# A change to a kernel

A Trainium2 kernel in raw Bass. Each change is traced through the code before it is run; then its result is given, and at the end why.

## The inputs

From the reference program:

~~~python
kernel_name = 'mk_gps_d2_gnn_r32_fb1e00'
~~~

The reference program's inputs, by name, type and shape:

~~~text
x: float32 [625, 512]
src: int32 [10000]
dst: int32 [10000]
L0_gnn_t0: float32 [1]
L0_gnn_mw1_0: float32 [512, 1024]
L0_gnn_mb1_0: float32 [1024]
L0_gnn_mlg_0: float32 [1024]
L0_gnn_mlb_0: float32 [1024]
L0_gnn_mw2_0: float32 [1024, 512]
L0_gnn_mb2_0: float32 [512]
L0_gnn_t1: float32 [1]
L0_gnn_mw1_1: float32 [512, 1024]
L0_gnn_mb1_1: float32 [1024]
L0_gnn_mlg_1: float32 [1024]
L0_gnn_mlb_1: float32 [1024]
L0_gnn_mw2_1: float32 [1024, 512]
L0_gnn_mb2_1: float32 [512]
L0_gnn_t2: float32 [1]
L0_gnn_mw1_2: float32 [512, 1024]
L0_gnn_mb1_2: float32 [1024]
L0_gnn_mlg_2: float32 [1024]
L0_gnn_mlb_2: float32 [1024]
L0_gnn_mw2_2: float32 [1024, 512]
L0_gnn_mb2_2: float32 [512]
L0_gnn_lng_1: float32 [512]
L0_gnn_lnb_1: float32 [512]
L0_gnn_lng_2: float32 [512]
L0_gnn_lnb_2: float32 [512]
L0_gnn_cw: float32 [1536, 512]
L0_gnn_cb: float32 [512]
L0_mix_qkv_w: float32 [512, 1536]
L0_mix_qkv_b: float32 [1536]
L0_mix_ln_g: float32 [512]
L0_mix_ln_b: float32 [512]
L0_mix_out_w: float32 [512, 512]
L0_mix_out_b: float32 [512]
L0_ffn_Wg: float32 [512, 8]
L0_ffn_W1: float32 [8, 512, 64]
L0_ffn_b1: float32 [8, 64]
L0_ffn_W2: float32 [8, 64, 512]
L0_ffn_b2: float32 [8, 512]
L1_gnn_W_e: float32 [8, 512, 64]
L1_gnn_W_r: float32 [8, 512, 64]
L1_gnn_a: float32 [8, 320]
L1_mix_W_qkv: float32 [1536, 512]
L1_mix_b_qkv: float32 [1536]
L1_mix_W_out: float32 [512, 512]
L1_mix_b_out: float32 [512]
L1_ffn_Wg: float32 [512, 8]
L1_ffn_bg: float32 [8]
L1_ffn_W1: float32 [8, 512, 64]
L1_ffn_b1: float32 [8, 64]
L1_ffn_W2: float32 [8, 64, 512]
L1_ffn_b2: float32 [8, 512]
L1_ffn_Ws1: float32 [512, 64]
L1_ffn_bs1: float32 [64]
L1_ffn_Ws2: float32 [64, 512]
L1_ffn_bs2: float32 [512]
~~~

## The kernel

This version passes the check below. Parts that the changes do not touch are left out, as marked.

~~~python
from contextlib import ExitStack
import concourse.bass as bass
from concourse import mybir
F32 = mybir.dt.float32
F16 = mybir.dt.float16
F32R = mybir.dt.float32r
I32 = mybir.dt.int32
U32 = mybir.dt.uint32
ALU = mybir.AluOpType
ACT = mybir.ActivationFunctionType
AX_X = mybir.AxisListType.X
RMAX = bass.bass_isa.ReduceOp.max
N, E, D = 625, 10000, 512
P = 125
NT = N // P
ET = E // P
KC = D // 128
HID = 2 * D
HC = HID // 128
H, HD = 8, 64
LAYERS = 3
ONE_HOTS = 8
GATHERS = 4
TABLE = D + 2 * H
HEADROOM = 64.0
ARENA = 40500
HALF = 2 * ((N + 3) // 4)
PACK = 4096.0
CHUNKS = [(0, 3), (3, 6), (6, 10)]
LAG = 3
NO_EDGE = -1e30
LN_EPS = 1e-5
PI = 3.141592653589793
WX = D + HD + H
WIDE = 96
WP = D + WIDE
HW = 4 * WIDE
ROWS = [("mb1_0", HID), ("mb1_1", HID), ("mb1_2", HID), ("mb2_0", D), ("mb2_1", D), ("mb2_2", D),
# ... lines 39 to 41 left out
COLS = [("mlg_0", HC), ("mlb_0", HC), ("mlg_1", HC), ("mlb_1", HC), ("mlg_2", HC), ("mlb_2", HC),
        ("ln_g", KC), ("ln_b", KC), ("q_b", KC), ("k_b", KC), ("a_prd", KC), ("a_difT", KC)]
def offsets(parts):
    at, out = 0, {}
    for name, n in parts:
        out[name] = (at, n)
        at += n
    return out, at
ROW_AT, ROW_LEN = offsets(ROWS)
COL_AT, COL_LEN = offsets(COLS)
# ... lines 52 to 90 left out
def lagged(*steps):
    out = []
    for i in range(NT + len(steps) - 1):
        for n, step in enumerate(steps):
            if 0 <= i - n < NT:
                out += step(i - n) or []
    return out
class PsumRing:
    SLOTS = 4
    def __init__(self, psum, filled, emptied):
        self.psum, self.filled_sem, self.emptied_sem = psum, filled, emptied
        self.place, self.nth, count = {}, [], {"act": 0, "dve": 0}
        for k, (name, who) in enumerate(psum_jobs()):
            count[who] += 1
            self.place[name] = k
            self.nth.append((who, count[who]))
    def slot(self, name):
        return self.psum[self.place[name] % self.SLOTS]
    def claim(self, pe, name):
        k = self.place[name]
        if k >= self.SLOTS:
            who, n = self.nth[k - self.SLOTS]
            pe.wait_ge(self.emptied_sem[who], n)
        return self.slot(name)
    def filled(self, last_matmul):
        last_matmul.then_inc(self.filled_sem, 1)
    def wait_filled(self, eng, name):
        eng.wait_ge(self.filled_sem, self.place[name] + 1)
        return self.slot(name)
    def emptied(self, last_read, name):
        last_read.then_inc(self.emptied_sem[self.nth[self.place[name]][0]], 1)
    def wait_emptied(self, eng, name):
        who, n = self.nth[self.place[name]]
        eng.wait_ge(self.emptied_sem[who], n)
class Steps:
    def __init__(self, eng, sem):
        self.eng, self.sem, self.n = eng, sem, 0
    def did(self, ins):
        ins.then_inc(self.sem, 1)
        self.n += 1
        return self.n
    def wait(self, n=None):
        self.eng.wait_ge(self.sem, self.n if n is None else n)
def build_gps(nc, a, out):
    with ExitStack() as ctx:
        with nc.sbuf_tensor("arena", [128, ARENA], F32) as arena:
            pass
        rounded = {}
        for at, end, name in ((0, 13824, None), (13824, 18944, "ex_low"), (18944, 29184, None),
                              (29184, 34304, "high_0"), (34304, 39424, "high_1"),
                              (39424, ARENA, None)):
            rounded[name] = ctx.enter_context(
                nc.sbuf_tensor(name or f"beneath_{at}", [128, end - at], F32R))
        def sb(name, shape, dt=F32):
            return ctx.enter_context(nc.sbuf_tensor(name, shape, dt))
        signals = {}
        def sig(name):
            if name not in signals:
                signals[name] = ctx.enter_context(nc.semaphore(name))
            return signals[name]
        ps = ctx.enter_context(nc.psum_tensor("ps", [128, 4096], F32))
        ring = PsumRing([ps[:, 1024 * s:1024 * (s + 1)] for s in range(4)], sig("psum_filled"),
                        {"act": sig("scalar_emptied"), "dve": sig("vector_emptied")})
        table = nc.dram_tensor("table", (N, TABLE), F32, kind="Internal").ap()
        pairs = nc.dram_tensor("pairs", (N * N, H), F32, kind="Internal").ap()
# ... lines 156 to 163 left out
        tcol = sb("tcol", [128, LAYERS])
# ... lines 165 to 167 left out
        xn = sb("xn", [P, NT, D])
        xnT = sb("xnT", [128, KC, N])
        def view(at, *shape, parts=128):
            n = 1
            for s in shape:
                n *= s
            v = arena[0:parts, at:at + n]
            if len(shape) == 2:
                v = v.rearrange("p (a b) -> p a b", a=shape[0])
            if len(shape) == 3:
                v = v.rearrange("p (a b c) -> p a b c", a=shape[0], b=shape[1])
            return v
        def sm(k, *shape, parts=P):
            n = 1
            for s in shape:
                n *= s
            v = small[0:parts, 64 * k:64 * k + n]
            return v.rearrange("p (a b) -> p a b", a=shape[0]) if len(shape) == 2 else v
        def col(name, k, lo=0, hi=128):
            at = COL_AT[name][0] + k
            return cols[lo:hi, at:at + 1]
        def row(name, parts=P, lo=0, n=None):
            at, full = ROW_AT[name]
            n = n or full
            return a["rows"][at + lo:at + lo + n].partition_broadcast(parts)
# ... lines 193 to 200 left out
        ex = view(13824, NT, D, parts=P)
        exm = view(16384, NT, D, parts=P)
# ... lines 203 to 211 left out
        high = [high_0, high_1, high_1]
        ex_low, exm_low = low[:, 0], low[:, 1]
# ... lines 214 to 230 left out
        kv = view(11776, H * (HD + 1) + WIDE - HD - 1)
        qk = view(18944, NT, 2 * D, parts=P)
        kf = qk
        th = view(24064, NT, 2 * D, parts=P)
        qf = view(29184, NT, 2 * D, parts=P)
        q2 = view(34304, NT, D, parts=P)
        va = view(36864, NT * H * (HD + 1) + WIDE - HD - 1, parts=P)
        k3 = xn[:, :, :]
# ... lines 239 to 271 left out
        DT = N * H
        pt = [view(18916 + DT * s, DT, parts=P) for s in range(2)]
        S = view(28916, H, N, parts=P)
# ... lines 275 to 284 left out
        nrm2 = small[0:P, 256:336]
        rn = small[0:P, 336:416]
        tn = small[0:P, 416:496]
        pw = small[0:P, 496:536].rearrange("p (i h) -> p i h", i=NT)
        zt = small[0:P, 536:541]
# ... lines 290 to 292 left out
        minus_half = small[0:P, 960:1024]
# ... lines 294 to 305 left out
        def four_to_bank(k):
            return 512 * (k // 4) + P * (k % 4)
        block = ctx.enter_context(nc.Block())
        @block.sync
        def _(sp):
            def load(dst, src, name):
                sp.dma_start(dst, src).then_inc(sig(name), 16)
            def w(name):
                return a[name].rearrange("(k p) n -> p k n", p=128)
# ... lines 315 to 349 left out
            load(f0w1, w("f0_w1"), "f0_loaded")
            ring.wait_emptied(sp, ("num", LAYERS - 1, KC - 1))
            load(f0b1r, row("f0_b1"), "f0_loaded")
            ring.wait_emptied(sp, ("y", LAYERS - 1, NT - 1))
# ... lines 354 to 383 left out
        def _(pool):
# ... lines 385 to 394 left out
            pool.iota(io8, pattern=[[1, H]], base=0, channel_multiplier=0,
                      allow_small_or_imprecise_dtypes=True).then_inc(sig("ones_ready"), 1)
            st.did(pool.memset(minus_half, -0.5))
            st.wait()
            seen = [0]
            def rsqrt_ln(n=1):
                for _ in range(n):
                    i = seen[0] % NT
                    seen[0] += 1
                    pool.wait_ge(sig("variance_ready"), seen[0])
                    pool.tensor_tensor(rstd[:, i:i + 1], mv[:, i, 1:2], minus_half[:, 0:1],
                                       ALU.pow).then_inc(sig("rstd_ready"), 1)
            def largest_exponent(l):
                pool.wait_ge(sig("zmax_ready"), l + 1)
                pool.partition_all_reduce(zall, zmax, 128, RMAX).then_inc(sig("zall_ready"), 1)
            def leave_exm_low(l):
                for i in range(NT):
                    pool.wait_ge(sig("exm_high"), NT * l + i + 1)
                    pool.tensor_tensor(exm_low[:, i, :], exm[:, i, :],
                                       high[l][:, 1, i, :].bitcast(F32), ALU.subtract)\
                        .then_inc(sig("exm_low_ready"), 1)
            rsqrt_ln(NT)
            largest_exponent(0)
            leave_exm_low(0)
            pool.wait_ge(sig("square_sums"), NT)
            pool.tensor_tensor(rn, nrm2, minus_half[:, 0:1].to_broadcast([P, 80]),
                               ALU.pow).then_inc(sig("rnorm_ready"), 1)
            pool.wait_ge(sig("k_abs"), NT)
            st.did(pool.tensor_tensor(k3, k3, qk[:, :, D:2 * D], ALU.mult))
            st.wait()
            pool.tensor_tensor(k3, k3, qk[:, :, D:2 * D], ALU.mult).then_inc(sig("k_cubed"), 1)
            rsqrt_ln(NT)
            for l in range(LAYERS):
                lagged(lambda i: rsqrt_ln(), lambda i: None, lambda i: rsqrt_ln() if l else None)
                if l + 1 < LAYERS:
                    largest_exponent(l + 1)
                    leave_exm_low(l + 1)
            rsqrt_ln(2 * NT)
            pool.wait_ge(sig("table_stored"), 16 * NT)
            pool.wait_ge(sig("pairs_filled"), 16 * NT)
            def gather(k):
                pool.indirect_dma_start(
                    out=gs[:, k, :], out_offset=None, in_=table,
                    in_offset=bass.IndirectOffsetOnAxis(ap=ix[:, 3 * k:3 * k + 1], axis=0)
                ).then_inc(sig(f"gathered_{k}"), 16)
                pool.indirect_dma_start(
                    out=gd[:, k, :], out_offset=None, in_=table,
                    in_offset=bass.IndirectOffsetOnAxis(ap=ix[:, 3 * k + 1:3 * k + 2], axis=0)
                ).then_inc(sig(f"gathered_{k}"), 16)
            def scatter(k):
                pool.indirect_dma_start(
                    out=pairs, out_offset=bass.IndirectOffsetOnAxis(
                        ap=ix[:, 3 * k + 2:3 * k + 3], axis=0),
                    in_=sc[:, k, :], in_offset=None).then_inc(sig("scattered"), 16)
            for k in range(GATHERS):
                pool.wait_ge(sig("indices_ready"), k + 1)
                gather(k)
            def gather_and_scatter(it, k):
                pool.wait_ge(sig("indices_ready"), it * GATHERS + k + 1)
                pool.sem_inc(sig("gathers_begun"), 1)
                gather(k)
                pool.wait_ge(sig("scores_ready"), it * GATHERS + (k - GATHERS + 1))
                if not (isinstance(it, int) and it == 1 and k == 0):
                    pool.wait_ge(sig("scattered"), it * (16 * GATHERS) + 16 * (k - GATHERS))
                pool.sem_inc(sig("scatters_begun"), 1)
                scatter(k)
# ... lines 461 to 476 left out
        def _(pe):
            mm = pe.matmul
            def turn(name, src_of, widths, at_of=None):
                slot = ring.claim(pe, name)
                for k, n in enumerate(widths):
                    at = at_of(k)
                    src = src_of(k)
                    rows = src.shape[0]
                    last = pe.transpose(slot[0:n, at:at + rows], src, ident[0:rows, 0:rows])
                ring.filled(last)
            def product(slot, m, lhsT_of, rhs_of, ks, n, extra=None):
                for lo in range(0, n, 512):
                    hi = min(lo + 512, n)
                    for k in range(ks):
                        last = mm(slot[0:m, lo:hi], lhsT_of(k), rhs_of(k)[:, lo:hi],
                                  start=(k == 0), stop=(k == ks - 1))
                return last
            def nodes(t, i):
                return lambda k: t[:, k, P * i:P * (i + 1)]
# ... lines 496 to 512 left out
            def turn_xn(n):
                for i in range(NT):
                    pe.wait_ge(sig("xn_ready"), NT * n + i + 1)
                    turn(("xnT", n, i), lambda k: xn[:, i, 128 * k:128 * (k + 1)], [128] * KC,
                         four_to_bank)
# ... lines 518 to 526 left out
            def head_at(h):
                return 512 * (h // 4) + WIDE * (h % 4)
            def mix0():
# ... lines 530 to 540 left out
                def turn_q(i):
                    pe.wait_ge(sig("qf_ready"), i + 1)
                    turn(("qfT", i), lambda k: qf[:, i, 128 * k:128 * (k + 1)], [128] * H,
                         four_to_bank)
                def attend(i):
                    slot = ring.claim(pe, ("mo", i))
                    ring.wait_emptied(pe, ("kv",))
                    ring.wait_emptied(pe, ("qfT", i))
                    for h in range(H):
                        at = head_at(h)
                        last = mm(slot[0:P, at:at + WIDE], qfT[:, i % 2, P * h:P * (h + 1)],
                                  kv[:, (HD + 1) * h:(HD + 1) * h + WIDE], start=True, stop=True,
                                  skip_group_check=True)
                    ring.filled(last)
                def turn_out(i):
                    pe.wait_ge(sig("mo_ready"), i + 1)
                    turn(("moT", i), lambda k: mo[:, i % 2, 128 * k:128 * (k + 1)], [128] * KC,
                         four_to_bank)
                def project(i):
                    slot = ring.claim(pe, ("mw", i))
                    ring.wait_emptied(pe, ("moT", i))
                    ring.filled(product(slot, P, lambda k: moT[:, i % 2, P * k:P * (k + 1)],
                                        lambda k: wo[:, k, :], KC, D))
                lagged(turn_q, attend, turn_out, project)
            for l in range(LAYERS):
                if l == 0:
                    pe.wait_ge(sig("counts_ready"), 1)
                pe.wait_ge(sig("ex_low_ready"), NT * (l + 1))
                pe.wait_ge(sig("exm_low_ready"), NT * (l + 1))
                for j in range(KC):
# ... lines 571 to 586 left out
                def widen(i):
                    slot = ring.claim(pe, ("u", l, i))
                    ring.filled(product(slot, P, nodes(hT, i), lambda k: w1[:, k, :], KC, HID))
                def turn_hidden(i):
                    pe.wait_ge(sig("u_normed"), NT * l + i + 1)
                    turn(("gT", l, i), lambda k: u[:, i % 2, 128 * k:128 * (k + 1)], [128] * HC,
                         four_to_bank)
                def narrow(i):
                    slot = ring.claim(pe, ("y", l, i))
                    if i == 0:
                        pe.wait_ge(sig("w2_loaded"), 16 * (l + 1))
                    ring.wait_emptied(pe, ("gT", l, i))
                    ring.filled(product(slot, P, nodes(gT, i), lambda k: w2[:, k, :], HC, D))
# ... lines 600 to 618 left out
            def turn_f0(i):
                pe.wait_ge(sig("fg_ready"), i + 1)
                turn(("f0T", i), lambda k: fg1[:, i, 128 * k:128 * (k + 1)], [128] * KC,
                     four_to_bank)
            def out_f0(i):
                slot = ring.claim(pe, ("f0o", i))
                ring.wait_emptied(pe, ("f0T", i))
                for k in range(KC):
                    mm(slot[0:P, 0:D], fT[:, i % 2, P * k:P * (k + 1)], f0w2[:, k, :],
                       start=(k == 0), stop=False)
                ring.filled(mm(slot[0:P, 0:D], twos[:, :], f0b2, start=False, stop=True))
# ... lines 630 to 702 left out
            KX = HD + H + 1
            def turn_f1(i):
                pe.wait_ge(sig("g1_ready"), i + 1)
                turn(("f1T", i), lambda k: g1[:, i, 128 * k:min(128 * (k + 1), WX + 1)],
                     [128] * KC + [KX], four_to_bank)
            def out_f1(i):
                slot = ring.claim(pe, ("f1o", i))
                ring.wait_emptied(pe, ("f1T", i))
                for k in range(KC):
                    mm(slot[0:P, 0:D], g1T[:, i % 2, P * k:P * (k + 1)], f1w2[:, k, :],
                       start=(k == 0), stop=False)
                ring.filled(mm(slot[0:P, 0:D], g1T[0:KX, i % 2, 512:512 + P], f1w3,
                               start=False, stop=True))
            lagged(turn_f1, out_f1)
        @block.scalar
        def _(act):
            st = Steps(act, sig("scalar_step"))
            def copy(dst, src):
                return act.activation(dst, src, ACT.Copy)
            def empty_turned(name, dst, n, k=KC):
                slot = ring.wait_filled(act, name)
                ring.emptied(copy(dst, slot[0:128, 0:k * P].rearrange("p (k n) -> p k n", k=k)),
                             name)
            def xn_turned(n):
                for i in range(NT):
                    empty_turned(("xnT", n, i), xnT[:, :, P * i:P * (i + 1)], P)
            def exponentials(l):
                act.wait_ge(sig("zneg_ready"), l + 1)
                for i in range(NT):
                    act.activation(high[l][:, 0, i, :], ex[:, i, :], ACT.Exp,
                                   bias=zneg[0:P, :]).then_inc(sig("ex_high"), 1)
                    act.wait_ge(sig("ex_high"), NT * l + i + 1)
                    act.activation(ex[:, i, :], ex[:, i, :], ACT.Exp, bias=zneg[0:P, :])\
                       .then_inc(sig("ex_ready"), 1)
                for i in range(NT):
                    act.wait_ge(sig("exm_ready"), NT * l + i + 1)
                    act.activation(high[l][:, 1, i, :], exm[:, i, :], ACT.Copy)\
                       .then_inc(sig("exm_high"), 1)
            def copy_counts(n):
                act.wait_ge(sig("one_hots_used"), CHUNKS[n][1] * ONE_HOTS)
                if n:
                    act.wait_ge(sig("unpacked"), n)
                act.activation(raw, ps[0:P, 0:512 * NT].rearrange("p (i n) -> p i n", i=NT)
                               [:, :, 0:HALF], ACT.Copy).then_inc(sig("raw_copied"), 1)
            copy_counts(0)
            exponentials(0)
            copy_counts(1)
            copy_counts(2)
            xn_turned(0)
            for i in range(NT):
                ring.wait_emptied(act, ("qk", i))
                act.activation(th[:, i, :], qk[:, i, :], ACT.Square).then_inc(sig("squares"), 1)
                act.activation(k3[:, i, :], qk[:, i, D:], ACT.Abs).then_inc(sig("k_abs"), 1)
            act.wait_ge(sig("pairs_filled"), 16 * NT)
            act.wait_ge(sig("norms_ready"), 1)
            act.activation(pw, tn.rearrange("p (i s h) -> p i s h", i=NT, s=2)
                           [:, :, 0, :], ACT.Tanh).then_inc(sig("tanh_norm"), 1)
            for i in range(NT):
                act.wait_ge(sig("scaled"), i + 1)
                st.did(act.activation(q2[:, i, :], th[:, i, 0:D], ACT.Square))
            for i in range(NT):
                st.wait(st.n - NT + 1)
                st.did(act.activation(th[:, i, :], th[:, i, :], ACT.Tanh, scale=20.0))
            st.wait()
            act.wait_ge(sig("k_cubed"), 1)
            for f, s, n in ((kf, 1, "k_angles"), (qf, 0, "q_angles")):
                if f is qf:
                    ring.wait_filled(act, ("num", 0, KC - 1))
                for i in range(NT):
                    o = f[:, i, :].rearrange("p (h c e) -> p h c e", h=H, c=2)
                    t = th[:, i, D * s:D * (s + 1)].rearrange("p (h e) -> p h e", h=H)
                    act.activation(o[:, :, 0, :], t, ACT.Sin, scale=PI / 4, bias=PI / 2)\
                       .then_inc(sig(n), 1)
                    act.activation(o[:, :, 1, :], t, ACT.Sin, scale=PI / 4).then_inc(sig(n), 1)
            for i in range(NT):
                act.activation(q2[:, i, :], q2[:, i, :], ACT.Ln, bias=1e-19)\
                   .then_inc(sig("q_logs"), 1)
            for i in range(NT):
                act.wait_ge(sig("q_powers"), i + 1)
                act.activation(q2[:, i, :], q2[:, i, :], ACT.Exp).then_inc(sig("q_feats"), 1)
            def q_turned(i):
                slot = ring.wait_filled(act, ("qfT", i))
                if i == 0:
                    act.wait_ge(sig("q_angles"), 2 * NT)
                if i >= 2:
                    ring.wait_filled(act, ("mo", i - 2))
                o = qfT[:, i % 2, :].rearrange("p (b n) -> p b n", b=2)
                v = slot.rearrange("p (b n) -> p b n", b=2)[:, :, 0:4 * P]
                ring.emptied(copy(o, v), ("qfT", i))
            def mo_turned(i):
                slot = ring.wait_filled(act, ("moT", i))
                if i >= 2:
                    ring.wait_filled(act, ("mw", i - 2))
                for k in range(KC):
                    last = act.activation(moT[:, i % 2, P * k:P * (k + 1)],
                                          slot[:, P * k:P * (k + 1)], ACT.Identity,
                                          scale=col("ln_g", k), bias=col("ln_b", k))
                ring.emptied(last, ("moT", i))
            act.wait_ge(sig("cols_loaded"), 32)
            lagged(q_turned, lambda i: None, mo_turned)
            for l in range(LAYERS):
                for i in range(NT):
                    slot = ring.wait_filled(act, ("gT", l, i))
                    for k in range(HC):
                        at = four_to_bank(k)
                        last = act.activation(gT[:, k, P * i:P * (i + 1)], slot[:, at:at + P],
                                              ACT.Relu, scale=col(f"mlg_{l}", k),
                                              bias=col(f"mlb_{l}", k))
                    ring.emptied(last, ("gT", l, i))
# ... lines 812 to 830 left out
            def edge_turns(lo, hi):
                with act.Fori(lo, hi) as it:
                    for k in range(GATHERS):
                        act.wait_ge(sig("differences"), it * GATHERS + k + 1)
                        act.activation(dif[:, k, :], dif[:, k, :], ACT.Abs)\
                           .then_inc(sig("abs_ready"), 1)
            def kq_turned(*js):
                for j in js:
                    slot = ring.wait_filled(act, ("kT", j))
                    ring.emptied(act.activation(ek[:, j, :], slot[:, 0:N], ACT.Identity,
                                                bias=col("k_b", j)), ("kT", j))
                    slot = ring.wait_filled(act, ("qT", j))
                    ring.emptied(act.activation(qT[:, j, :], slot[:, 0:N], ACT.Identity,
                                                bias=col("q_b", j)), ("qT", j))
            def k_exponentials():
                for j in range(KC):
                    act.wait_ge(sig("kmax_ready"), j + 1)
                    act.activation(ek[:, j, :], ek[:, j, :], ACT.Exp, bias=kmax[:, j:j + 1],
                                   accum_out=ksum[:, j:j + 1]).then_inc(sig("ek_ready"), 1)
            def k_natural():
                ring.wait_emptied(act, ("v1", NT - 1))
                for j in range(KC):
                    slot = ring.wait_filled(act, ("kn", j))
                    ring.emptied(copy(kn[:, :, 128 * j:128 * (j + 1)],
                                      slot[0:P, 0:NT * 128].rearrange("p (i c) -> p i c", i=NT)),
                                 ("kn", j))
            def out_turned():
                for j in range(KC):
                    slot = ring.wait_filled(act, ("oT", j))
                    ring.emptied(copy(oT[:, j, :], slot[:, 0:N]), ("oT", j))
# ... lines 861 to 896 left out
        def _(v):
            st = Steps(v, sig("vector_step"))
            TT, TS, STT = v.tensor_tensor, v.tensor_scalar, v.scalar_tensor_tensor
            lns, lns_done = [0], [0]
            def ln_stats(parts):
                i = lns[0] % NT
                lns[0] += 1
                for n, part in enumerate(parts):
                    st.did(v.bn_stats(stat[:, 12 * i + 6 * n:12 * i + 6 * (n + 1)], part))
                st.wait()
                st.did(v.bn_aggr(mv[:, i, :], stat[:, 12 * i:12 * i + 6 * len(parts)]))
                st.wait()
                TS(mv[:, i, 1:2], mv[:, i, 1:2], LN_EPS, None, ALU.add)\
                    .then_inc(sig("variance_ready"), 1)
            def ln_apply(dst, src):
                i = lns_done[0] % NT
                lns_done[0] += 1
                v.wait_ge(sig("rstd_ready"), lns_done[0])
                return TS(dst, src, mv[:, i, 0:1], rstd[:, i:i + 1], ALU.subtract, ALU.mult)
            def ln_x():
                for i in range(NT):
                    ln_stats([x[:, i, :]])
                for i in range(NT):
                    ln_apply(xn[:, i, :], x[:, i, :]).then_inc(sig("xn_ready"), 1)
            st.did(v.memset(iota16z[:, :], 0.0))
            st.wait()
# ... lines 923 to 934 left out
            st.did(STT(out=dstm, in0=above, scalar=-float(HALF), in1=dstf, op0=ALU.mult,
                       op1=ALU.add))
            st.did(TS(dstw, above, PACK - 1, 1.0, ALU.mult, ALU.add))
            st.wait()
            def one_hots(k, t):
                TS(one_hot[:, k, 0, :], iota16, srcf[:, t], None, ALU.is_equal)\
                    .then_inc(sig("one_hots_ready"), 1)
                TS(one_hot[:, k, 1, 0:HALF], iota16[:, 0:HALF], dstm[:, t], dstw[:, t],
                   ALU.is_equal, ALU.mult)\
                    .then_inc(sig("one_hots_ready"), 1)
# ... lines 945 to 947 left out
            ln_x()
            def one_hot_turns(lo, hi):
                with v.Fori(lo, hi) as it:
                    for k in range(ONE_HOTS):
                        v.wait_ge(sig("one_hots_used"), it * ONE_HOTS + (k + 1 - ONE_HOTS))
                        one_hots(k, bass.ds(it * ONE_HOTS + k, 1))
            def messages(l, i):
                st.did(TS(exm[:, i, :], (xl if l else xn)[:, i, :], 0.0, 1e-7, ALU.max, ALU.add))
                st.wait()
                st.did(TS(ex[:, i, :], exm[:, i, :], tcol[0:P, l:l + 1], None, ALU.mult))
                st.wait()
                st.did(v.reduce_max(zt[:, i:i + 1], ex[:, i, :], AX_X))
            def largest_exponent(l):
                st.wait()
                v.reduce_max(zmax[0:P, :], zt, AX_X).then_inc(sig("zmax_ready"), 1)
                v.wait_ge(sig("zall_ready"), l + 1)
                TS(zneg, zall, -1.0, HEADROOM, ALU.mult, ALU.add).then_inc(sig("zneg_ready"), 1)
            def weigh(l, i):
                v.wait_ge(sig("ex_ready"), NT * l + i + 1)
                TT(exm[:, i, :], exm[:, i, :], ex[:, i, :], ALU.mult).then_inc(sig("exm_ready"), 1)
                v.wait_ge(sig("exm_ready"), NT * l + i + 1)
                TT(ex_low[:, i, :], ex[:, i, :], high[l][:, 0, i, :].bitcast(F32),
                   ALU.subtract).then_inc(sig("ex_low_ready"), 1)
            lower, higher = counts[:, :, 0:HALF], counts[:, :, HALF:]
            def unpack(n):
                v.wait_ge(sig("raw_copied"), n + 1)
                st.did(TS(upper, raw, 1 / PACK, (1 - PACK / 2) / PACK, ALU.mult, ALU.add))
                st.wait()
                st.did(TS(upper, upper, 1.5 * 2 ** 23, -1.5 * 2 ** 23, ALU.add, ALU.add))
                st.wait()
                st.did(STT(out=raw, in0=upper, scalar=-PACK, in1=raw, op0=ALU.mult, op1=ALU.add))
                if n == 0:
                    st.did(v.tensor_copy(higher, upper))
                    st.wait()
                    v.tensor_copy(lower, raw).then_inc(sig("unpacked"), 1)
                    return
                v.wait_ge(sig("unpacked"), n)
                st.did(TT(higher, higher.bitcast(F32), upper, ALU.add))
                st.wait()
                last = TT(lower, lower.bitcast(F32), raw, ALU.add)
                last.then_inc(sig("unpacked" if n + 1 < len(CHUNKS) else "counts_ready"), 1)
            one_hot_turns(1, 3)
            v.wait_ge(sig("cols_loaded"), 32)
            for i in range(NT):
                messages(0, i)
            largest_exponent(0)
            one_hot_turns(3, 4)
            unpack(0)
            one_hot_turns(4, 5)
            for i in range(NT):
                weigh(0, i)
            one_hot_turns(5, 7)
            unpack(1)
            one_hot_turns(7, 10)
            unpack(2)
            def heads(slot, parts=P):
                return slot[0:parts, :].rearrange("p (b n) -> p b n", b=2)[:, :, 0:HW]\
                    .rearrange("p b (h e) -> p b h e", h=4)[:, :, :, 0:HD + 1]
            v.wait_ge(sig("mix0_loaded"), 48)
            v.wait_ge(sig("counts_ready"), 1)
            va4 = va[:, 0:NT * H * (HD + 1)].rearrange("p (i h e) -> p i h e", i=NT, h=H)
            v.memset(va[:, 0:NT * H * (HD + 1)].rearrange("p (g e) -> p g e", e=HD + 1)
                     [:, :, HD:HD + 1], 1.0).then_inc(sig("va_ones"), 1)
            v.memset(va[:, NT * H * (HD + 1):], 0.0).then_inc(sig("va_ones"), 1)
            st.did(v.memset(kv[:, H * (HD + 1):], 0.0))
            def squares(i):
                v.wait_ge(sig("squares"), i + 1)
                v.tensor_reduce(nrm2[:, 16 * i:16 * (i + 1)],
                                th[:, i, :].rearrange("p (g e) -> p g e", e=HD),
                                AX_X, ALU.add).then_inc(sig("square_sums"), 1)
            for i in range(NT):
                slot = ring.wait_filled(v, ("qk", i))
                ring.emptied(TT(qk[:, i, :], slot[0:P, :], qkvr[:, 0:2 * D], ALU.add), ("qk", i))
                slot = ring.wait_filled(v, ("v", i))
                ring.emptied(TT(va4[:, i, :, 0:HD],
                                slot[0:P, 0:D].rearrange("p (h e) -> p h e", h=H),
                                qkvr[:, 2 * D:].rearrange("p (h e) -> p h e", h=H), ALU.add),
                             ("v", i))
                if i >= 1:
                    squares(i - 1)
            squares(NT - 1)
            v.wait_ge(sig("square_sums"), NT)
            v.wait_ge(sig("rnorm_ready"), 1)
            TT(tn, nrm2, rn, ALU.mult).then_inc(sig("norms_ready"), 1)
            for i in range(NT):
                TT(th[:, i, :].rearrange("p (g e) -> p g e", e=HD),
                   qk[:, i, :].rearrange("p (g e) -> p g e", e=HD),
                   rn[:, 16 * i:16 * (i + 1)].unsqueeze(2).to_broadcast([P, 16, HD]),
                   ALU.mult).then_inc(sig("scaled"), 1)
            def aggregate(l, j):
                xT, r = (xlT if l else xnT), rec[j % 2]
                r2 = r.rearrange("p (b n) -> p b n", b=2)
                def halves(slot):
                    return slot.rearrange("p (b n) -> p b n", b=2)[:, :, 0:HALF]
                slot = ring.wait_filled(v, ("den", l, j))
                if KC * l + j >= 2:
                    ring.wait_emptied(v, ("num", *divmod(KC * l + j - 2, KC)))
                st.did(TS(r2, halves(slot), 1e-37, None, ALU.max))
                st.wait()
                ring.emptied(v.reciprocal(r, r), ("den", l, j))
                ring.wait_emptied(v, ("den", l, j))
                slot = ring.wait_filled(v, ("num", l, j))
                ring.emptied(TT(r2, r2, halves(slot), ALU.mult), ("num", l, j))
                ring.wait_emptied(v, ("num", l, j))
                TT(xT[:, j, :], xT[:, j, :], r[:, 0:N], ALU.add).then_inc(sig("hT_ready"), 1)
            aggregate(0, 0)
            v.wait_ge(sig("tanh_norm"), 1)
            st.did(TS(pw, pw, 1.5, 0.75, ALU.mult, ALU.add))
            def feature(f, m, i):
                o = f[:, i, :].rearrange("p (h c e) -> p h c e", h=H, c=2)
                b = m[:, i, :].rearrange("p (h e) -> p h e", h=H).unsqueeze(2)\
                    .to_broadcast([P, H, 2, HD])
                return TT(o, o, b, ALU.mult)
            v.wait_ge(sig("k_cubed"), 1)
            for i in range(NT):
                v.wait_ge(sig("k_angles"), 2 * (i + 1))
                feature(kf, k3, i).then_inc(sig("kf_ready"), 1)
            aggregate(0, 1)
            st.wait()
            for i in range(NT):
                v.wait_ge(sig("q_logs"), i + 1)
                TT(q2[:, i, :].rearrange("p (h e) -> p h e", h=H),
                   q2[:, i, :].rearrange("p (h e) -> p h e", h=H),
                   pw[:, i, :].unsqueeze(2).to_broadcast([P, H, HD]),
                   ALU.mult).then_inc(sig("q_powers"), 1)
            aggregate(0, 2)
            for i in range(NT):
                v.wait_ge(sig("q_feats"), i + 1)
                v.wait_ge(sig("q_angles"), 2 * (i + 1))
                feature(qf, q2, i).then_inc(sig("qf_ready"), 1)
            aggregate(0, 3)
            slot = ring.wait_filled(v, ("kv",))
            ring.emptied(TS(kv[:, 0:H * (HD + 1)].rearrange("p (b h e) -> p b h e", b=2, h=4),
                            heads(slot, 128), 1.0 / N, None, ALU.mult), ("kv",))
            def divide_heads(dst, slot, eps):
                s = heads(slot)
                r = rden[:, 0:H].rearrange("p (b h) -> p b h", b=2)
                st.did(TS(r, s[:, :, :, HD], eps, None, ALU.add))
                st.wait()
                st.did(v.reciprocal(r, r))
                st.wait()
                return TT(dst.rearrange("p (b h e) -> p b h e", b=2, h=4), s[:, :, :, 0:HD],
                          r.unsqueeze(3).to_broadcast([P, 2, 4, HD]), ALU.mult)
            def attended(i):
                slot = ring.wait_filled(v, ("mo", i))
                if i >= 2:
                    ring.wait_filled(v, ("moT", i - 2))
                ring.emptied(divide_heads(mo[:, i % 2, :], slot, 1e-6), ("mo", i))
                ring.wait_emptied(v, ("mo", i))
                ln_stats([mo[:, i % 2, :]])
                ln_apply(mo[:, i % 2, :], mo[:, i % 2, :]).then_inc(sig("mo_ready"), 1)
            def add_to_x(name, i):
                slot = ring.wait_filled(v, name)
                ring.emptied(TT(x[:, i, :], x[:, i, :], slot[0:P, 0:D], ALU.add), name)
            lagged(attended, lambda i: None, lambda i: add_to_x(("mw", i), i))
            v.wait_ge(sig("bias_loaded"), 32)
            ring.wait_emptied(v, ("mw", NT - 1))
            for n in range(2):
                st.did(TT(x[:, :, :], x[:, :, :],
                          biasr[:, D * n:D * (n + 1)].unsqueeze(1).to_broadcast([P, NT, D]),
                          ALU.add))
                st.wait()
            for l in range(LAYERS):
                if l:
                    for j in range(KC):
                        aggregate(l, j)
                v.wait_ge(sig("b1_loaded"), 16 * (l + 1))
                v.wait_ge(sig("b2_loaded"), 16 * (l + 1))
                if l:
                    v.wait_ge(sig("lng_loaded"), 32 * l)
                for i in range(NT + 2):
# ... lines 1119 to 1126 left out
                    if j >= 0:
                        if l and NT * (l - 1) + j:
                            v.wait_ge(sig("xl_ready"), NT * (l - 1) + j)
                        slot = ring.wait_filled(v, ("y", l, j))
                        y = ytmp if l else xl[:, j, :]
                        ring.emptied(TT(y, slot[0:P, 0:D], b2r, ALU.add), ("y", l, j))
                        ring.wait_emptied(v, ("y", l, j))
# ... lines 1134 to 1137 left out
                    if j >= 0:
                        if l:
# ... lines 1140 to 1145 left out
                            STT(out=xl[:, j, :], in0=y, scalar=0.0, in1=xl[:, j, :],
                                op0=ALU.max, op1=ALU.add).then_inc(sig("xl_ready"), 1)
                            v.wait_ge(sig("xl_ready"), NT * (l - 1) + j + 1)
                        if l + 1 < LAYERS:
# ... lines 1150 to 1169 left out
            def two_weights(gap, exp):
                TT(p12[:, 1, :], top8[:, :, 1], top8[:, :, 0], ALU.subtract)\
                    .then_inc(sig(gap), 1)
                v.wait_ge(sig(exp), 1)
                st.did(TS(p12[:, 2, :], p12[:, 0, :], 1.0, None, ALU.add))
                st.wait()
                st.did(v.reciprocal(p12[:, 2, :], p12[:, 2, :]))
                st.wait()
                st.did(TT(p12[:, 0, :], p12[:, 0, :], p12[:, 2, :], ALU.mult))
                st.wait()
# ... lines 1180 to 1199 left out
            for i in range(NT):
# ... lines 1201 to 1217 left out
                v.tensor_reduce(hr[:, i, D + H:D + 2 * H],
                                tmp[:, 0, :].rearrange("p (h e) -> p h e", h=H),
                                AX_X, ALU.add).then_inc(sig("table_ready"), 1)
                v.wait_ge(sig("table_ready"), i + 1)
            ring.wait_emptied(v, ("hrT", NT - 1))
# ... lines 1223 to 1229 left out
            def k_largest(*js):
                for j in js:
                    ring.wait_emptied(v, ("kT", j))
                    v.tensor_reduce(kmax[:, j:j + 1], ek[:, j, :], AX_X, ALU.max, negate=True)\
                        .then_inc(sig("kmax_ready"), 1)
            def values():
                for i in range(NT):
                    slot = ring.wait_filled(v, ("v1", i))
                    ring.emptied(TT(v1[:, i, :], slot[0:P, 0:D], v1r, ALU.add), ("v1", i))
# ... lines 1239 to 1251 left out
            def mix1_out():
                for i in range(NT):
                    slot = ring.wait_filled(v, ("y1", i))
                    st.did(TT(x[:, i, :], x[:, i, :], b1or, ALU.add))
                    st.wait()
                    ring.emptied(TT(x[:, i, :], x[:, i, :], slot[0:P, 0:D], ALU.add), ("y1", i))
            def index(k, t):
                v.tensor_copy(ix[:, 3 * k:3 * k + 1], srci[:, t]).then_inc(sig("gat_step"), 1)
                v.tensor_copy(ix[:, 3 * k + 1:3 * k + 2], dsti[:, t])\
                    .then_inc(sig("indices_ready"), 1)
            def difference(k, landed):
                v.wait_ge(sig(f"gathered_{k}"), landed)
                TT(dif[:, k, :], gs[:, k, 0:D], gd[:, k, 0:D], ALU.subtract)\
                    .then_inc(sig("differences"), 1)
                TT(e8[:, k, :], gs[:, k, D + H:D + 2 * H], gd[:, k, D:D + H], ALU.add)\
                    .then_inc(sig("gat_ends"), 1)
            def score(k, t, number, sent):
# ... lines 1269 to 1274 left out
                v.tensor_reduce(sc[:, k, :], dif[:, k, :].rearrange("p (h e) -> p h e", h=H),
                                AX_X, ALU.add).then_inc(sig("gat_sums"), 1)
                v.tensor_copy(ix[:, 3 * k + 2:3 * k + 3], pairi[:, t])\
                    .then_inc(sig("gat_pairs"), 1)
# ... lines 1279 to 1289 left out
            def edge_tile(it, k):
                def ready():
                    difference(k, (it + 1) * 32)
                    index(k, bass.ds((it + 1) * GATHERS + k, 1))
                if k:
                    ready()
                sent = (it - 1) * (16 * GATHERS) + 16 * k
                score((k - 1) % GATHERS, bass.ds(it * GATHERS + (k - 1), 1), it * GATHERS + k,
                      None if isinstance(it, int) and sent == 0 else sent)
                if not k:
                    ready()
            for k in range(GATHERS):
                edge_tile(1, k)
            def edge_turns(lo, hi):
                with v.Fori(lo, hi) as it:
                    for k in range(GATHERS):
                        edge_tile(it, k)
# ... lines 1307 to 1316 left out
            LAST = ET - GATHERS
# ... lines 1318 to 1321 left out
            for g in range(NT * H + LAG):
                i, h = divmod(g, H)
                if i < NT:
# ... lines 1325 to 1339 left out
                    STT(out=S[:, h, :], in0=S[:, h, :], scalar=0.2, in1=S[:, h, :],
                        op0=ALU.mult, op1=ALU.max).then_inc(sig("leaky_ready"), 1)
                if g >= LAG and (g - LAG) % H == H - 1:
                    j = (g - LAG) // H
# ... lines 1344 to 1362 left out
            for i in range(NT):
# ... lines 1364 to 1373 left out
                STT(out=h3, in0=h3, scalar=0.0, in1=comb.unsqueeze(2).to_broadcast([P, H, HD]),
                    op0=ALU.max, op1=ALU.mult).then_inc(sig("g1_ready"), 1)
            for i in range(NT):
                add_to_x(("f1o", i), i)
def lay_out(i):
    import numpy as np
    heads = i["L1_gnn_a"].reshape(H, 5, HD).transpose(1, 0, 2).reshape(5, H * HD)
# ... lines 1381 to 1392 left out
    def experts(w):
        return w.transpose(1, 0, 2).reshape(D, H * HD)
    def zeros(rows, columns):
        return np.zeros((rows, columns), np.float32)
# ... lines 1397 to 1413 left out
def kernel(**inputs):
    import numpy as np
    import concourse.bacc as bacc
    from concourse.bass_utils import run_bass_kernel_spmd
    nc = bacc.Bacc("TRN2", target_bir_lowering=False, num_devices=1)
    laid = lay_out({n: np.asarray(v) for n, v in inputs.items()})
    arrays = {f"in_{n}": v for n, v in laid.items()}
    aps = {n: nc.dram_tensor(f"in_{n}", v.shape, mybir.dt.from_np(v.dtype),
                             kind="ExternalInput").ap() for n, v in laid.items()}
    out = nc.dram_tensor("out", (N, D), F32, kind="ExternalOutput").ap()
    build_gps(nc, aps, out)
    return run_bass_kernel_spmd(nc, [arrays], core_ids=[0]).results[0]["out"]
~~~

## The check

Each version is built for the chip and then run in the instruction-level simulator with its race detector on. The run must end, and the outputs must be finite and agree with the reference within bounds. A version can fail by a data race, a semaphore race, a deadlock, NaN or inf, wrong values, a read of memory that it has not written, or a refusal by the build. The simulator fills memory that was never written with NaN and refuses most reads of bytes that still belong to an earlier tile.

## Change 1, to the kernel above

~~~diff
--- before.py
+++ after.py
@@ -414,15 +414,34 @@
                                        high[l][:, 1, i, :].bitcast(F32), ALU.subtract)\
                         .then_inc(sig("exm_low_ready"), 1)
             rsqrt_ln(NT)
+            pool.wait_ge(sig("cols_loaded"), 32)
+            for i in range(NT):
+                pool.wait_ge(sig("xn_ready"), i + 1)
+                st.did(pool.tensor_scalar(exm[:, i, :], xn[:, i, :], 0.0, 1e-7, ALU.max, ALU.add))
+                st.wait()
+                pool.tensor_scalar(ex[:, i, :], exm[:, i, :], tcol[0:P, 0:1], None, ALU.mult)\
+                    .then_inc(sig("messages_ready"), 1)
             largest_exponent(0)
+            for i in range(NT):
+                pool.wait_ge(sig("ex_ready"), i + 1)
+                pool.tensor_tensor(exm[:, i, :], exm[:, i, :], ex[:, i, :], ALU.mult)\
+                    .then_inc(sig("exm_ready"), 1)
+                pool.wait_ge(sig("exm_ready"), i + 1)
+                pool.tensor_tensor(ex_low[:, i, :], ex[:, i, :], high[0][:, 0, i, :].bitcast(F32),
+                                   ALU.subtract).then_inc(sig("ex_low_ready"), 1)
             leave_exm_low(0)
-            pool.wait_ge(sig("square_sums"), NT)
-            pool.tensor_tensor(rn, nrm2, minus_half[:, 0:1].to_broadcast([P, 80]),
-                               ALU.pow).then_inc(sig("rnorm_ready"), 1)
-            pool.wait_ge(sig("k_abs"), NT)
-            st.did(pool.tensor_tensor(k3, k3, qk[:, :, D:2 * D], ALU.mult))
-            st.wait()
-            pool.tensor_tensor(k3, k3, qk[:, :, D:2 * D], ALU.mult).then_inc(sig("k_cubed"), 1)
+            def norms():
+                pool.wait_ge(sig("square_sums"), NT)
+                pool.tensor_tensor(rn, nrm2, minus_half[:, 0:1].to_broadcast([P, 80]),
+                                   ALU.pow).then_inc(sig("rnorm_ready"), 1)
+            for i in range(NT):
+                if i == NT - 1:
+                    norms()
+                pool.wait_ge(sig("k_abs"), i + 1)
+                st.did(pool.tensor_tensor(k3[:, i, :], k3[:, i, :], qk[:, i, D:], ALU.mult))
+                st.wait()
+                pool.tensor_tensor(k3[:, i, :], k3[:, i, :], qk[:, i, D:], ALU.mult)\
+                    .then_inc(sig("k_cubed"), 1)
             rsqrt_ln(NT)
             for l in range(LAYERS):
                 lagged(lambda i: rsqrt_ln(), lambda i: None, lambda i: rsqrt_ln() if l else None)
@@ -753,27 +772,37 @@
                 ring.wait_emptied(act, ("qk", i))
                 act.activation(th[:, i, :], qk[:, i, :], ACT.Square).then_inc(sig("squares"), 1)
                 act.activation(k3[:, i, :], qk[:, i, D:], ACT.Abs).then_inc(sig("k_abs"), 1)
-            act.wait_ge(sig("pairs_filled"), 16 * NT)
             act.wait_ge(sig("norms_ready"), 1)
             act.activation(pw, tn.rearrange("p (i s h) -> p i s h", i=NT, s=2)
                            [:, :, 0, :], ACT.Tanh).then_inc(sig("tanh_norm"), 1)
-            for i in range(NT):
-                act.wait_ge(sig("scaled"), i + 1)
-                st.did(act.activation(q2[:, i, :], th[:, i, 0:D], ACT.Square))
-            for i in range(NT):
-                st.wait(st.n - NT + 1)
-                st.did(act.activation(th[:, i, :], th[:, i, :], ACT.Tanh, scale=20.0))
-            st.wait()
-            act.wait_ge(sig("k_cubed"), 1)
-            for f, s, n in ((kf, 1, "k_angles"), (qf, 0, "q_angles")):
-                if f is qf:
-                    ring.wait_filled(act, ("num", 0, KC - 1))
-                for i in range(NT):
+            def halves_tanh(s):
+                for i in range(NT):
+                    act.wait_ge(sig("scaled_k" if s else "scaled_q"), i + 1)
+                    t = th[:, i, D * s:D * (s + 1)]
+                    if not s:
+                        st.wait(st.n - NT + i + 1)
+                    act.activation(t, t, ACT.Tanh, scale=20.0).then_inc(sig("tanh_done"), 1)
+            def angles(f, s, name):
+                for i in range(NT):
+                    act.wait_ge(sig("tanh_done"), NT * (1 - s) + i + 1)
+                    if s:
+                        act.wait_ge(sig("scaled_q"), i + 1)
                     o = f[:, i, :].rearrange("p (h c e) -> p h c e", h=H, c=2)
                     t = th[:, i, D * s:D * (s + 1)].rearrange("p (h e) -> p h e", h=H)
                     act.activation(o[:, :, 0, :], t, ACT.Sin, scale=PI / 4, bias=PI / 2)\
-                       .then_inc(sig(n), 1)
-                    act.activation(o[:, :, 1, :], t, ACT.Sin, scale=PI / 4).then_inc(sig(n), 1)
+                       .then_inc(sig(name), 1)
+                    act.activation(o[:, :, 1, :], t, ACT.Sin, scale=PI / 4)\
+                       .then_inc(sig(name), 1)
+            halves_tanh(1)
+            act.wait_ge(sig("k_cubed"), NT)
+            angles(kf, 1, "k_angles")
+            act.wait_ge(sig("pairs_filled"), 16 * NT)
+            for i in range(NT):
+                act.wait_ge(sig("scaled_q"), i + 1)
+                st.did(act.activation(q2[:, i, :], th[:, i, 0:D], ACT.Square))
+            halves_tanh(0)
+            ring.wait_filled(act, ("num", 0, KC - 1))
+            angles(qf, 0, "q_angles")
             for i in range(NT):
                 act.activation(q2[:, i, :], q2[:, i, :], ACT.Ln, bias=1e-19)\
                    .then_inc(sig("q_logs"), 1)
@@ -986,17 +1015,13 @@
                 st.wait()
                 last = TT(lower, lower.bitcast(F32), raw, ALU.add)
                 last.then_inc(sig("unpacked" if n + 1 < len(CHUNKS) else "counts_ready"), 1)
-            one_hot_turns(1, 3)
-            v.wait_ge(sig("cols_loaded"), 32)
-            for i in range(NT):
-                messages(0, i)
+            one_hot_turns(1, 4)
+            unpack(0)
+            for i in range(NT):
+                v.wait_ge(sig("messages_ready"), i + 1)
+                st.did(v.reduce_max(zt[:, i:i + 1], ex[:, i, :], AX_X))
             largest_exponent(0)
-            one_hot_turns(3, 4)
-            unpack(0)
-            one_hot_turns(4, 5)
-            for i in range(NT):
-                weigh(0, i)
-            one_hot_turns(5, 7)
+            one_hot_turns(4, 7)
             unpack(1)
             one_hot_turns(7, 10)
             unpack(2)
@@ -1029,11 +1054,12 @@
             v.wait_ge(sig("square_sums"), NT)
             v.wait_ge(sig("rnorm_ready"), 1)
             TT(tn, nrm2, rn, ALU.mult).then_inc(sig("norms_ready"), 1)
-            for i in range(NT):
-                TT(th[:, i, :].rearrange("p (g e) -> p g e", e=HD),
-                   qk[:, i, :].rearrange("p (g e) -> p g e", e=HD),
-                   rn[:, 16 * i:16 * (i + 1)].unsqueeze(2).to_broadcast([P, 16, HD]),
-                   ALU.mult).then_inc(sig("scaled"), 1)
+            for s, name in ((1, "scaled_k"), (0, "scaled_q")):
+                for i in range(NT):
+                    TT(th[:, i, D * s:D * (s + 1)].rearrange("p (g e) -> p g e", e=HD),
+                       qk[:, i, D * s:D * (s + 1)].rearrange("p (g e) -> p g e", e=HD),
+                       rn[:, 16 * i + H * s:16 * i + H * (s + 1)].unsqueeze(2)
+                       .to_broadcast([P, H, HD]), ALU.mult).then_inc(sig(name), 1)
             def aggregate(l, j):
                 xT, r = (xlT if l else xnT), rec[j % 2]
                 r2 = r.rearrange("p (b n) -> p b n", b=2)
@@ -1051,6 +1077,7 @@
                 ring.wait_emptied(v, ("num", l, j))
                 TT(xT[:, j, :], xT[:, j, :], r[:, 0:N], ALU.add).then_inc(sig("hT_ready"), 1)
             aggregate(0, 0)
+            aggregate(0, 1)
             v.wait_ge(sig("tanh_norm"), 1)
             st.did(TS(pw, pw, 1.5, 0.75, ALU.mult, ALU.add))
             def feature(f, m, i):
@@ -1058,11 +1085,15 @@
                 b = m[:, i, :].rearrange("p (h e) -> p h e", h=H).unsqueeze(2)\
                     .to_broadcast([P, H, 2, HD])
                 return TT(o, o, b, ALU.mult)
-            v.wait_ge(sig("k_cubed"), 1)
+            v.wait_ge(sig("k_cubed"), NT)
             for i in range(NT):
                 v.wait_ge(sig("k_angles"), 2 * (i + 1))
                 feature(kf, k3, i).then_inc(sig("kf_ready"), 1)
-            aggregate(0, 1)
+            aggregate(0, 2)
+            aggregate(0, 3)
+            slot = ring.wait_filled(v, ("kv",))
+            ring.emptied(TS(kv[:, 0:H * (HD + 1)].rearrange("p (b h e) -> p b h e", b=2, h=4),
+                            heads(slot, 128), 1.0 / N, None, ALU.mult), ("kv",))
             st.wait()
             for i in range(NT):
                 v.wait_ge(sig("q_logs"), i + 1)
@@ -1070,15 +1101,10 @@
                    q2[:, i, :].rearrange("p (h e) -> p h e", h=H),
                    pw[:, i, :].unsqueeze(2).to_broadcast([P, H, HD]),
                    ALU.mult).then_inc(sig("q_powers"), 1)
-            aggregate(0, 2)
             for i in range(NT):
                 v.wait_ge(sig("q_feats"), i + 1)
                 v.wait_ge(sig("q_angles"), 2 * (i + 1))
                 feature(qf, q2, i).then_inc(sig("qf_ready"), 1)
-            aggregate(0, 3)
-            slot = ring.wait_filled(v, ("kv",))
-            ring.emptied(TS(kv[:, 0:H * (HD + 1)].rearrange("p (b h e) -> p b h e", b=2, h=4),
-                            heads(slot, 128), 1.0 / N, None, ALU.mult), ("kv",))
             def divide_heads(dst, slot, eps):
                 s = heads(slot)
                 r = rden[:, 0:H].rearrange("p (b h) -> p b h", b=2)
~~~

### Trace

1. Hunks in order.
 - Pool: waits `cols_loaded` and `xn_ready`, writes `exm`, `ex`, increments new `messages_ready`; after `largest_exponent(0)` it does layer 0's weighing (`exm_ready`, `ex_low_ready`). The `k3` cube goes per node tile, `k_cubed` rises 1 to 5, and `norms()` sits before tile 4.
 - Scalar: `scaled` splits into `scaled_k`/`scaled_q`, new `tanh_done`; the `pairs_filled` wait moves after the k angles; per-half tanh.
 - Vector: `messages(0, i)` and `weigh(0, i)` go; `one_hot_turns(1, 4)`, `unpack(0)`, then the maxima; a split scaling loop; `aggregate` and the `kv` evacuation move earlier.

2. Pool messages. `exm[:, i, :]` is written from `xn[:, i, :]` after `xn_ready` i+1, then `st.wait()`, then `ex` is read from `exm` and `tcol`. The `st` count is Pool's own and follows `did`. `tcol` was read by Vector under the same `cols_loaded` 32, so that count covers it. Operands are SBUF fp32, a [P,1] scalar or immediates, which Pool may touch. Can Pool wait for ever? `rsqrt_ln(NT)` comes first and supplies `rstd_ready`, which `ln_apply` needs before raising `xn_ready`; no cycle.

3. Do `ex` and `exm` now get written too early? They sit at 13824..18944 and are live while one-hot turns 3 to 9 run in the passing code, so one-hot buffers cannot share them. Vector's setup before `ln_x` precedes `xn_ready`. The left-out views (lines 203 to 211 and 214 to 230 among them) decide the rest; apart from `ex_low`, no printed line shows another occupant.

4. Who still relies on Vector's removed `cols_loaded` wait? `messages(l, i)` for l≥1 reads `tcol` on Vector. Pool waited 32, then raised `messages_ready`, on which Vector waits before the maxima: ordered transitively.

5. The maxima. Vector waits `messages_ready` i+1, reduces `ex[:, i]` into `zt` with `st.did`; `largest_exponent` does `st.wait()`, and then zmax, zall, zneg. Scalar overwrites `ex` only after `zneg_ready` 1, hence after every reduction and every Pool message. Closed.

6. Weighing on Pool. Trip i=0: `ex_ready` 1, then exm *= ex, `exm_ready` 1, wait for 1, then `ex_low[:,0] = ex - high`. `ex_low` is named at the same bytes as `ex` (13824), so this may be in place; the read of `ex` by the product is finished by the `exm_ready` wait. `high[0][:, 0]` was written before: Scalar waits on `ex_high` before the instruction that raises `ex_ready`. Scalar's copy of `exm` waits `exm_ready` i+1, and `leave_exm_low` waits `exm_high`. Last trip i=4 uses 5. Scalar issues all five `ex` exponentials before its first `exm_ready` wait, so there is no cycle.

7. Can two engines' increments meet one wait? `exm_ready` and `ex_low_ready` get 1..5 from Pool and 6.. from Vector in layer 1. Vector's layer 1 weigh waits `ex_ready` 6, raised by Scalar after `exponentials(0)` waited `exm_ready` 5. For `ex_low_ready`, PE waits 5 before the layer 0 products that Vector consumes ahead of layer 1. Ordered both times.

8. One-hot order. Vector it=3 waits `one_hots_used` 17..24, met by the first chunk's products (turns 0 to 2). `unpack(0)` needs `raw_copied` 1, where `copy_counts(0)` waits 24 and precedes `exponentials(0)`. Then turns 4 to 6: it=4 waits 25..32, which needs PE past turn 3. `unpack(1)` needs `raw_copied` 2, where `copy_counts(1)` waits 48 and `unpacked` 1 after `exponentials(0)`; that depends on zneg and Pool, both already served. `raw` is rewritten only after `unpacked` 1. No cycle.

9. Is `xn` still being read when Scalar writes `k3` over it? Every Pool read of `xn` finishes before its `messages_ready`; Vector waits all five long before it empties `("qk", i)`, on which Scalar waits. Closed.

10. Cube per tile. Pool waits `k_abs` i+1; tile i of `k3` and `qk` only. At i=4 `norms()` waits `square_sums` 5: Vector needs `squares` 5 from Scalar, which waits nothing from Pool there. `k_cubed` ends at 5, and both printed waits use `NT`. Should a left-out wait use `scaled` or `k_cubed` 1, the result would change; none is printed.

11. Scaling halves. q is the first D of `th`, k the second. `rn[:, 16*i + H*s : ...]` picks eight heads: i=4, s=1 gives 72..80, within 80. `th` was read by the squares reductions, waited for by `square_sums` NT.

12. Scalar halves. `halves_tanh(1)` waits `scaled_k` i+1, `tanh_done` 1..5. `angles(kf, 1)` waits `tanh_done` i+1 and `scaled_q` i+1 because `kf` is `qk`: Vector's q reads are done, its k reads too by `tanh_done`, Pool's by `k_cubed` 5. Then five q2 squares with `st.did`; `halves_tanh(0)` waits `st.n - 5 + i + 1`, i.e. square i, before overwriting `th` q in place. `angles(qf, 0)` waits `tanh_done` 6..10. `qf` lies on high_0 (29184..34304), still preceded by `wait_filled(("num", 0, KC - 1))`.

13. Moved `pairs_filled`. Now unguarded: `pw`, tanh of the k half, `kf`. `th` and `qk` were already written by Scalar and Vector without this wait in the passing version, so the DMA source cannot be there under the race detector. `pw` is 40 columns of `small`; the fill source is in left-out lines. `q2` and `qf` remain guarded.

14. Vector's reordered empties: den/num 0..3 then `kv`, the same relative order on the ring, so emptied counts keep their meaning. Could `aggregate(0, 1)` before `kf_ready` deadlock? Only if PE ran `kv` before den 1; the printed `for j in KC` loop and `mix0` as a separate function suggest products first, but the call site is left out. `aggregate(0, 2)` needs den/num slots freed by aggregate 0. `kv` needs `kf_ready` 5, given before. Scalar's q angles need num 3, whose slot needs only earlier Vector empties. Vector's q powers then wait `q_logs`: no cycle in the printed lines.

15. `pw` update is `st.did`, and `st.wait()` still stands before the q powers. `feature(kf, k3, i)` waits `k_cubed` 5 and `k_angles`. `rec[j % 2]` keeps its own wait on num j-2. Values are the same formulas.

16. No fault is found. The riskiest access is Pool's in-place `ex_low` over `ex`, closed by `pool.wait_ge(sig("exm_ready"), i + 1)`; residual doubt lies in left-out waits on renamed semaphores, the `mix0` call site and the fill source. The forecast is a pass.

Verdict before the run: it passes the check (chance of passing: 84 in 100).

### Result

The version passed the check.

## Why change 1 passed

A near version failed with a data race:

~~~text
RaceCondition: Single-core race (core 0)
WRITE(arena) without proper synchronization with prior op READ(arena) which is DVE instruction #237, but this WRITE is only synchronized with DVE instructions through #236.
Prior Instruction I-5176 : DVE TensorTensor out=[dt.float32@arena_set+24064:[[40500, 125], [1, 512]]] in=[dt.float32@arena_set+18944:[[40500, 125], [1, 512]], dt.float32@small_set+336:[[1024, 125], [1, 8], [0, 64]]] op=AluOpType.mult  update:S[scaled_q]++1
[cut]
~~~

From that version to this one:

~~~diff
--- before.py
+++ after.py
@@ -781,9 +781,11 @@
                     t = th[:, i, D * s:D * (s + 1)]
                     if not s:
-                        st.wait(st.n - 0)
+                        st.wait(st.n - NT + i + 1)
                     act.activation(t, t, ACT.Tanh, scale=20.0).then_inc(sig("tanh_done"), 1)
             def angles(f, s, name):
                 for i in range(NT):
                     act.wait_ge(sig("tanh_done"), NT * (1 - s) + i + 1)
+                    if s:
+                        act.wait_ge(sig("scaled_q"), i + 1)
                     o = f[:, i, :].rearrange("p (h c e) -> p h c e", h=H, c=2)
                     t = th[:, i, D * s:D * (s + 1)].rearrange("p (h e) -> p h e", h=H)
~~~

The change splits `scaled` into `scaled_k` and `scaled_q`, and Vector writes all five k halves before the first q half. `kf` is `qk`, so the first `ACT.Sin` of `angles(kf, 1, "k_angles")` overwrites columns from 18944, where Vector's first q scaling still reads `qk`.

The k-side waits do not cover that read. `halves_tanh(1)` has waited `scaled_k` up to 5, `tanh_done` follows from that, and `k_cubed` concerns Pool. The line that keeps the order is `act.wait_ge(sig("scaled_q"), i + 1)` under `if s:`.

The near version lacks it. Its message names the reader: the DVE `TensorTensor` with input `arena_set+18944` and output `arena_set+24064`, updating `scaled_q`, which is instruction #237. The write is synchronized only through #236, which fits the fifth `scaled_k`. The message is cut before the writer, so the `Sin` into `kf` tile 0 is the likely one.

The other differing line, `st.wait(st.n - NT + i + 1)`, loosens a wait and cannot be the cure. In the kernel before the change, one `scaled` covered both halves, and all five were waited for before any `Sin`.

The deciding rule, that a write must be ordered after an earlier read on another engine, comes from the message.

The trace in hindsight. The forecast was right. Step 12 decided it: it saw that `kf` is `qk` and closed the write over Vector's q reads with `scaled_q` i+1, the line the near version lacks. Step 16 ranked the in-place `ex_low` as riskiest; the near run broke at the place step 12 had closed.



Recounted: `one_hots_used` 17..24 and 25..32, `raw_copied` behind 24 and 48, `rn` 72..80, `tanh_done` 6..10, squares 1..5.

Steps 3, 10, 13 and 14 leaned on left-out lines: other views, unseen waits on renamed semaphores, the `pairs_filled` source and the `mix0` call site. The pass settles these for the simulator only; the chip was not run.

To carry over. When one semaphore that covered two halves of a buffer is split so that one half proceeds earlier, check every write in place over the whole buffer, and that it also waits for the reads now counted by the other semaphore.
